# A change to a kernel

A Trainium2 kernel in raw Bass. Each change is traced through the code before it is run; then its result is given, and at the end why.

## The inputs

The reference program's inputs, by name, type and shape:

~~~text
x: float32 [32, 128, 128]
ctx_1024: float32 [32, 128, 128]
mask_BxS2_bf1: bool [32, 128]
mask_BxS_ik0: int32 [32, 128]
L0_xattn_Wq: float32 [128, 128]
L0_xattn_bq: float32 [128]
L0_xattn_Wk: float32 [128, 128]
L0_xattn_bk: float32 [128]
L0_xattn_Wv: float32 [128, 128]
L0_xattn_bv: float32 [128]
L0_xattn_Wo: float32 [128, 128]
L0_xattn_bo: float32 [128]
L0_ffn_w_gate: float32 [128, 8]
L0_ffn_w1: float32 [8, 128, 512]
L0_ffn_w2: float32 [8, 512, 128]
L1_xattn_Wq: float32 [128, 1024]
L1_xattn_Wkv: float32 [128, 2048]
L1_xattn_Wout: float32 [1024, 128]
L1_xattn_bout: float32 [128]
L1_ffn_w1: float32 [128, 512]
L1_ffn_b1: float32 [512]
L1_ffn_w2: float32 [512, 128]
L1_ffn_b2: float32 [128]
~~~

## The kernel

This version passes the check below. Parts that the changes do not touch are left out, as marked.

~~~python
import concourse.bass as bass
from concourse import mybir
from contextlib import ExitStack
FP32 = mybir.dt.float32
FP32R = mybir.dt.float32r
BF16 = mybir.dt.bfloat16
U8 = mybir.dt.uint8
U32 = mybir.dt.uint32
I32 = mybir.dt.int32
ALU = mybir.AluOpType
ACT = mybir.ActivationFunctionType
AXX = mybir.AxisListType.X
NB = 32
P = 128
NH = 16
G = 4
NU = NH // G
DH0 = P // NH
DH1 = 64
INNER = NH * DH1
PAIRS = INNER // P
NE = 8
# ... lines 23 to 28 stand in the diff
FILL1 = 1e6
def bf16_parts(value):
    import numpy as np
    parts, rest = [], np.float32(value)
    for _ in range(3):
        bits = np.array([rest], np.float32).view(np.uint32)
        part = ((bits + 0x7FFF + ((bits >> 16) & 1)) & 0xFFFF0000).astype(np.uint32).view(np.float32)[0]
        parts.append(float(part))
        rest = np.float32(rest - part)
    return parts
def over_steps(engine, step, first, last, ahead, behind=2):
    loop_start = (behind + 1) // 2
    loop_end = (NB - 1 - ahead) // 2
    for n in range(first, 2 * loop_start):
        step(n, n % 2)
    with engine.Fori(loop_start, loop_end) as i:
        step(i * 2, 0)
        step(i * 2 + 1, 1)
    for n in range(2 * loop_end, last + 1):
        step(n, n % 2)
def exists(m):
    return not isinstance(m, int) or 0 <= m < NB
def loads(m, p):
    return 8 * (m - p) + 16
def is_first(n):
    return isinstance(n, int) and n == -1
def wait(engine, semaphore, value):
    if isinstance(value, int) and value <= 0:
        return
    engine.wait_ge(semaphore, value)
def build(nc, x, ctx_in, mask_keys, mask_queries, wq0, bq0, wk0, bk0, wv0, bv0, wo0, bo0,
          gate_w, moe_w1, moe_w2, wq1, wkv1, wout1, bout1, ffn_w1, ffn_b1, ffn_w2, ffn_b2, out, c_dram, xs, ys):
    ctx = ExitStack()
    with ctx:
        def sb(name, shape, dt=FP32):
            return ctx.enter_context(nc.sbuf_tensor(name, shape, dt))
# ... lines 65 to 67 left out
        bank = [ctx.enter_context(nc.psum_tensor(f"bank{i}", [P, 512], FP32)) for i in range(8)]
        S_BANK, T_BANK = bank[0:2], bank[2:4]
        M_BANK, M2_BANK = bank[7], bank[5]
        ident = sb("ident", [P, P])
        identb = sb("identb", [P, P], BF16)
        ones3 = sb("ones3", [3, P], BF16)
        one1 = sb("one1", [1, 1])
        ones_row = sb("ones_row", [3, 512], BF16)
# ... lines 76 to 81 stand in the diff
        X = sb("X", [P, NB, P])
        nat0 = sb("nat0", [P, 4, P])
        wqk_rep = sb("wqk_rep", [P, 2, NU, P])
# ... lines 85 to 95 left out
        mq_i = sb("mq_i", [NB, P], I32)
# ... lines 97 to 106 left out
        gw = sb("gw", [P, NE])
        w1 = sb("w1", [P, NE, HC * P])
        w2 = sb("w2", [P, NE, HC, P])
# ... lines 110 to 114 left out
        veps = sb("veps", [P, 3, 1])
        rstd = sb("rstd", [P, 3, 1])
# ... lines 117 to 119 left out
        QF = sb("QF", [P, 2, NU, P])
        HF = sb("HF", [P, 2, NU, P])
        QS = sb("QS", [P, 2, NU, P], FP32R)
# ... lines 123 to 129 stand in the diff
        nmx = sb("nmx", [P, 2, NH])
        den = sb("den", [P, 2, NH])
        rden = sb("rden", [P, 2, NH])
        PR = sb("PR", [P, NU, G * P])
        PT = sb("PT", [P, 2, G * P])
# ... lines 135 to 145 stand in the diff
        egap = sb("egap", [P, NB])
# ... lines 147 to 152 stand in the diff
        gidx = sb("gidx", [P, 2, 2], U32)
        GY = QF[:, 0, :, :].rearrange("p (a i) s -> p a i s", a=2)
        acc = QF[:, 1, 0:2, :]
# ... lines 156 to 160 left out
        def wait_apart(engine, *counts):
            counts = [(s, v if isinstance(v, int) else engine.to_reg(v)) for s, v in counts]
            engine.wait_ge(const_ready, 1)
            for s, v in counts:
                wait(engine, s, v)
        def names(prefix, words):
            return {w: sem(f"{prefix}_{w}") for w in words.split()}
# ... lines 168 to 174 stand in the diff
        block = ctx.enter_context(nc.Block())
        x_v = x.rearrange("b s d -> s b d")
        flat_mask = mask_keys.rearrange("b s -> (b s)")
        def norm_dve_stats(dve, s, prev_x, m, p):
            if prev_x is not None:
                wait(dve, prev_x, m + 1)
            nc.vector.bn_stats(stats[:, p, :], X[:, m, :]).then_inc(s["stat"], 1)
            wait_apart(dve, (s["stat"], m + 1), (s["rstd"], m - 1))
            nc.vector.bn_aggr(mv[:, p, :], stats[:, p, :]).then_inc(s["var"], 1)
        def norm_pool(pool, s, m, p):
            p = 2 if s is d or s is rt else p
            wait_apart(pool, (s["var"], m + 1))
            nc.gpsimd.tensor_scalar(veps[:, p, :], mv[:, p, 1:2], EPS, None, ALU.add).then_inc(s["veps"], 1)
            wait(pool, s["veps"], m + 1)
            wait(pool, s["xn"], m if s is d or s is rt else m - 1)
            nc.gpsimd.tensor_tensor(rstd[:, p, :], veps[:, p, :], expo[:], ALU.pow).then_inc(s["rstd"], 1)
        def norm_dve_apply(dve, s, m, p):
            wait(dve, s["rstd"], m + 1)
            wait(dve, s["tr"], m - 1)
            nc.vector.tensor_scalar(XN[:, p, :], X[:, m, :], mv[:, p, 0:1], rstd[:, p, :],
                                    ALU.subtract, ALU.mult).then_inc(s["xn"], 1)
        def norm_alone_stats(dve, s, prev, m):
            wait_apart(dve, (prev, m + 1))
            nc.vector.bn_stats(stats[:, 2, :], X[:, bass.ds(m, 1), :].rearrange("p o d -> p (o d)")).then_inc(s["stat"], 1)
            wait_apart(dve, (s["stat"], m + 1), (s["rstd"], m))
            nc.vector.bn_aggr(mv[:, 2, :], stats[:, 2, :]).then_inc(s["var"], 1)
        def norm_alone_apply(dve, s, m):
            wait(dve, s["rstd"], m + 1)
            wait(dve, s["tr"], m)
            if s is rt:
                wait(dve, s["kept"], m)
            nc.vector.tensor_scalar(XND[:], X[:, bass.ds(m, 1), :].rearrange("p o d -> p (o d)"), mv[:, 2, 0:1],
                                    rstd[:, 2, :], ALU.subtract, ALU.mult).then_inc(s["xn"], 1)
        def load_ctx(sp, s, m, p):
            wait(sp, s["tr"], m - 1)
            sp.dma_start(CX[:, p, :], ctx_in[m]).then_inc(s[f"ctx{p}"], 16)
        def scale_pool(pool, s, m, p, g):
            wait(pool, s["rd"], NU * m + g + 1)
            unit = PR[:, g, :].rearrange("p (j k) -> p j k", j=G)
            nc.gpsimd.tensor_tensor(unit, unit, rden[:, p, G * g:G * g + G].unsqueeze(2).broadcast_to([P, G, P]),
                                    ALU.mult).then_inc(s["nm"], 1)
        def diagonal(p):
            first = VZ[:, p, :, 0:DH0]
            (row, (step, count), inner) = first.ap
            return bass.AP(first.tensor, first.offset, [row, [step + DH0, count], inner])
        def scaled_units(n, p):
            return [(n - 1, 1 - p, NU - 1)] + [(n, p, g) for g in range(NU - 1)]
        def slots(n, p):
# ... lines 223 to 230 stand in the diff
                sp.dma_start(nat0[:, i, :], src).then_inc(ld_w0, 16)
            sp.dma_start(mq_i[:], mask_queries).then_inc(ld_setup, 16)
            for i, src in enumerate((bv0, bo0, bout1, ffn_b2)):
                sp.dma_start(brow_f[0:1, i, 0, :], src.unsqueeze(0)).then_inc(ld_setup, 16)
            for j in range(G):
                for r in range(REPS):
                    rows = slice((j * REPS + r) * DH0, (j * REPS + r + 1) * DH0)
                    for i, src in enumerate((bq0, bk0)):
                        sp.dma_start(bqk[rows, i, :], src.rearrange("(g j d) -> j d g", g=NU, j=G)[j]).then_inc(ld_setup, 16)
# ... lines 240 to 246 left out
            def step0(n, p):
                if exists(n + 2):
                    load_ctx(sp, a, n + 2, p)
                if exists(n + 1):
                    m = n + 1
                    wait_apart(sp, (a["ks"], m + 1), (a["s"], NU * (m - 1)))
                    for j in range(G):
                        rows = slice(j * REPS * DH0, (j + 1) * REPS * DH0)
                        sp.dma_start(KBD[rows, 1 - p, :, j, :].bitcast(FP32), KS[rows, :, :].bitcast(FP32)).then_inc(a["bd"], 16)
            sp.wait_ge(c_ready, 1)
            sp.dma_start(c_dram, mq_b[:]).then_inc(c_stored, 16)
# ... lines 258 to 285 stand in the diff
                if exists(n - 2):
                    wait(sp, d["x"], n - 1)
                    sp.dma_start(out[n - 2], acc[:, p, :]).then_inc(out_stored[p], 16)
            over_steps(sp, step1, -2, NB + 1, 3)
            sp.wait_ge(out_stored[0], 8 * NB)
            sp.wait_ge(out_stored[1], 8 * NB)
        @block.gpsimd
        def _(pool):
            nc.gpsimd.memset(ident[:], 0.0).then_inc(pool_self, 1)
# ... lines 295 to 305 stand in the diff
            for k, low in ((0, (2, 3)), (1, (1, 3))):
                row = patt[0:1, 2 * k:2 * k + 2, :].rearrange("o k (j r d) -> o k j r d", j=G, r=REPS)
                for r in range(REPS):
                    nc.gpsimd.memset(row[:, 0, :, r, :], -1.0 if r in low else 1.0)
                    nc.gpsimd.memset(row[:, 1, :, r, :], 1.0 if r in low else 0.0)
            pool.wait_ge(pool_self, 2)
            nc.gpsimd.affine_select(out=upper[:], in_=upper[:], compare_op=ALU.is_gt, fill=0.0, base=0,
                                    pattern=[[1, P]], channel_multiplier=-1).then_inc(pool_self, 1)
            nc.gpsimd.affine_select(out=ident[:], in_=ident[:], compare_op=ALU.not_equal, fill=1.0, base=0,
                                    pattern=[[-1, P]], channel_multiplier=1).then_inc(pool_self, 1)
# ... lines 316 to 318 left out
            def step0(n, p):
                for k, (m, r, g) in enumerate(scaled_units(n, p)):
                    if exists(m):
                        scale_pool(pool, a, m, r, g)
                    if k == 0 and exists(n - 2):
# ... lines 324 to 340 stand in the diff
                for k, (m, r, g) in enumerate(scaled_units(n, p)):
                    if exists(m):
                        scale_pool(pool, c, m, r, g)
# ... lines 344 to 347 left out
                    if k == 2 and exists(n + 3):
                        g = n + 3
                        wait_apart(pool, (mix["done"], g - 1))
                        nc.gpsimd.tensor_copy(gidx[:, 1 - p, :].unsqueeze(2), slot[:, :, bass.ds(g, 1)]).then_inc(mix["idx"], 1)
                        wait_apart(pool, (mix["idx"], g + 1))
                        for i in range(2):
                            nc.gpsimd.indirect_dma_start(GY[:, 1 - p, i, :], None, ys,
                                                         bass.IndirectOffsetOnAxis(gidx[:, 1 - p, i:i + 1], 0)).then_inc(mix[f"g{1 - p}"], 16)
            over_steps(pool, step1, -3, NB + 1, 3)
        @block.scalar
        def _(act):
            for t, src in ((gw[:], gate_w), (w1[:], moe_w1.rearrange("e d h -> d e h")),
                           (w2[:], moe_w2.rearrange("e (c p) d -> p e c d", p=P)), (f1[:], ffn_w1),
                           (f2[:], ffn_w2.rearrange("(c p) d -> p c d", p=P)), (fb1[:], ffn_b1.rearrange("(c p) -> p c", p=P))):
                act.dma_start(t, src).then_inc(ld_ffn, 16)
            for t, src in ((nat1[:, 0, :], wq1), (nat1[:, 1, :], wkv1[:, 0:INNER]), (wv1[:], wkv1[:, INNER:]),
                           (wout[:], wout1.rearrange("(c p) d -> p c d", p=P))):
                act.dma_start(t, src).then_inc(ld_w1, 16)
            def read_xct(s, m, p, both, free_sem, free_count):
                M_BANK = M2_BANK if s is a else bank[7]
                act.wait_ge(s["tr"], m + 1)
                wait(act, free_sem, free_count)
                k = 2 if both else 1
                nc.scalar.activation(XCT[:, p, 0:k, :], M_BANK[:, 0:k * P].rearrange("p (k s) -> p k s", k=k),
                                     ACT.Copy).then_inc(s["xct"], 1)
            def exponentials(s, m, p, g):
                wait_apart(act, (s["mx"], NU * m + g + 1), (s["t"], NU * (m - 1) + g + 1))
                for j in range(G):
                    h = G * g + j
                    last = nc.scalar.activation(PR[:, g, j * P:(j + 1) * P], S_BANK[g % 2][:, j * P:(j + 1) * P], ACT.Exp,
                                                bias=nmx[:, p, h:h + 1], accum_out=den[:, p, h:h + 1])
                last.then_inc(s["e"], 1)
# ... lines 380 to 383 left out
            def step0(n, p):
# ... lines 385 to 387 left out
                if exists(n):
                    exponentials(a, n, p, 0)
                    exponentials(a, n, p, 1)
                if exists(n - 1):
                    read_PT(a, n - 1, 3)
                if exists(m):
                    act.wait_ge(a["q"], m + 1)
                    wait(act, a["qs"], m)
                    for g in range(NU):
                        last = nc.scalar.activation(QF[:, 0, g, :], bank[4][:, g * P:(g + 1) * P], ACT.Identity,
                                                    bias=bqk[:, 0, g:g + 1], scale=float(DH0) ** -0.5)
                    last.then_inc(a["qf"], 1)
# ... lines 400 to 411 stand in the diff
                if exists(m):
                    act.wait_ge(a["v0"], m + 1)
                    wait(act, a["pv"], NU * (m - 1))
                    nc.scalar.activation(diagonal(q), M_BANK[:, 0:P].rearrange("p (h d) -> p h d", h=NH),
                                         ACT.Copy).then_inc(a["vc"], 1)
# ... lines 417 to 429 stand in the diff
                    act.wait_ge(c["v"], 2 * m + half + 1)
                    wait(act, c["pv"], NU * (m - 1))
                    nc.scalar.activation(V1[:, q, 8 * half:8 * half + 8, :], bank[4][:].rearrange("p (h d) -> p h d", h=8),
                                         ACT.Copy).then_inc(c["vc"], 1)
# ... lines 434 to 440 left out
                if exists(n):
                    exponentials(c, n, p, 0)
                if exists(n - 1):
                    read_heads(0)
                if exists(n):
                    exponentials(c, n, p, 1)
                if exists(n - 1):
                    read_PT(c, n - 1, 3)
                if exists(n):
                    exponentials(c, n, p, 2)
                if exists(n - 1):
                    read_heads(1)
                if exists(n):
                    exponentials(c, n, p, 3)
# ... lines 455 to 460 left out
            over_steps(act, step1, -2, NB + 1, 3)
        @block.vector
        def _(dve):
            chain = [0]
            def link(ins):
                chain[0] += 1
                ins.then_inc(dve_self, 1)
                dve.wait_ge(dve_self, chain[0])
# ... lines 469 to 472 left out
            nc.vector.tensor_tensor(brow_b[:, :, 2, :], brow_f[:, 0:4, 1, :], brow_b[:, :, 1, :],
                                    ALU.subtract).then_inc(parts_ready, 1)
# ... lines 475 to 479 left out
            nc.vector.tensor_tensor(mq_b[:, 2, :], mq_f[:, 2, :], mq_b[:, 1, :], ALU.subtract).then_inc(c_ready, 1)
# ... lines 481 to 484 left out
            for i in range(2):
                src = bank[1][:, i * P:(i + 1) * P].rearrange("p (g j d) -> p g j d", g=NU, j=G)
                dst = wqk_rep[:, i, :, :].rearrange("p g (j r d) -> p g j r d", j=G, r=REPS)
# ... lines 488 to 498 left out
            for g in range(NU):
                dve.wait_ge(set_pe, 7 + g)
                even_odd = A[:, 8 * (g // 2):8 * (g // 2) + 8, :].rearrange("p (j o) s -> p o j s", o=2)
                nc.vector.tensor_scalar(even_odd[:, g % 2], bank[2 + g % 2][:].rearrange("p (j s) -> p j s", j=G),
                                        float(DH1) ** -0.5, None, ALU.mult).then_inc(set_copy, 1)
            SETUP_COPIES = 1 + 4 + NU
            dve.wait_ge(set_copy, SETUP_COPIES)
            link(nc.vector.memset(VZ[:], 0.0))
            dve.wait_ge(ld_x, 64)
            def row_max(s, m, p, g):
                dve.wait_ge(s["s"], NU * m + g + 1)
                nc.vector.tensor_reduce(nmx[:, p, G * g:G * g + G], S_BANK[g % 2][:].rearrange("p (j k) -> p j k", j=G),
                                        AXX, ALU.max, negate=True).then_inc(s["mx"], 1)
# ... lines 512 to 518 left out
            def step0(n, p):
# ... lines 520 to 530 left out
                if exists(m):
                    dve.wait_ge(a["k"], m + 1)
                    for g in range(NU):
                        last = nc.vector.scalar_tensor_tensor(QF[:, 1, g, :], bank[4][:, g * P:(g + 1) * P],
                                                              bqk[:, 1, g:g + 1], mk_bc[:, bass.ds(m * P, P)],
                                                              ALU.add, ALU.mult)
                    last.then_inc(a["kf"], 1)
# ... lines 538 to 547 stand in the diff
                                            ALU.mult).then_inc(a["hk"], 1)
                    dve.wait_ge(a["hk"], m + 1)
# ... lines 550 to 561 stand in the diff
                    nc.vector.tensor_copy(XDT[:], M_BANK[:, 0:P]).then_inc(rt["xct"], 1)
                if exists(m):
                    dve.wait_ge(a["hq"], m + 1)
                    wait(dve, a["s"], NU * (m - 1))
                    nc.vector.scalar_tensor_tensor(QS[:, q, :, :], QF[:, 0, :, :], pcol[:, 1:2], HF[:, 0, :, :],
                                                   ALU.mult, ALU.add).then_inc(a["qs"], 1)
# ... lines 568 to 570 left out
                if exists(n + 2):
                    norm_dve_apply(dve, a, n + 2, p)
                if exists(n - 1):
# ... lines 574 to 612 stand in the diff
            link(nc.vector.tensor_scalar(tiles[:, 1, 1:NE + 1], tiles[:, 0, 0:NE], 1.0, None, ALU.add))
            now, other, shift = 1, 2, 1
            while shift < NE + 1:
                nc.vector.tensor_copy(tiles[:, other, 0:shift], tiles[:, now, 0:shift])
                link(nc.vector.tensor_tensor(tiles[:, other, shift:], tiles[:, now, shift:], tiles[:, now, 0:NE + 1 - shift], ALU.add))
# ... lines 618 to 633 stand in the diff
            with dve.Fori(0, total) as t:
                dve.wait_ge(b["tr"], t + 2)
                dve.wait_ge(b["h1"], t + 1)
                nc.vector.tensor_copy(XT.rearrange("p h s -> p (h s)"), bank[2][:, 0:TILE]).then_inc(b["xt"], 1)
                for k in range(2):
                    dve.wait_ge(b[f"y{k}"], t + 1)
                    dve.wait_ge(b["st"], t * 16)
                    nc.vector.tensor_copy(YB[:, k, :], bank[4 + k][:, 0:P]).then_inc(b[f"yc{k}"], 1)
            def step1(n, p):
# ... lines 643 to 654 left out
                if exists(n + 2):
                    g = n + 2
                    dve.wait_ge(mix[f"g{p}"], 2 * loads(g, p))
                    xrow = X[:, bass.ds(g, 1), :].rearrange("p o d -> p (o d)")
                def add_experts(i, done):
                    nc.vector.scalar_tensor_tensor(xrow, GY[:, p, i, :], gate[:, i, bass.ds(n + 2, 1)], xrow,
                                                   ALU.mult, ALU.add).then_inc(mix[done], 1)
# ... lines 662 to 680 left out
                if exists(n - 2):
                    dve.wait_ge(d["tr"], n - 1)
                    wait(dve, d["h"], n - 2)
                    nc.vector.tensor_copy(XDT[:], bank[7][:, 0:P]).then_inc(d["xct"], 1)
# ... lines 685 to 706 left out
                if exists(n - 2):
                    dve.wait_ge(d["y"], n - 1)
                    wait(dve, out_stored[p], loads(n - 4, p))
                    nc.vector.tensor_tensor(acc[:, p, :], bank[7][:, 0:P],
                                            X[:, bass.ds(n - 2, 1), :].rearrange("p o d -> p (o d)"),
                                            ALU.add).then_inc(d["x"], 1)
                if exists(n - 1):
                    dve.wait_ge(c["o"], n)
                    xrow = X[:, bass.ds(n - 1, 1), :].rearrange("p o d -> p (o d)")
                    nc.vector.tensor_tensor(xrow, bank[7][:, 0:P], xrow, ALU.add).then_inc(c["x"], 1)
            over_steps(dve, step1, -2, NB + 1, 3)
        @block.tensor
        def _(pe):
            mm = nc.tensor.matmul
# ... lines 721 to 736 left out
            for g in range(NU):
                pe.wait_ge(set_copy, 1 + 4 + max(0, g - 1))
                for j in range(G):
                    h = 8 * (g // 2) + 2 * j + g % 2
                    rows = slice(DH1 * (h % 2), DH1 * (h % 2 + 1))
# ... lines 742 to 747 left out
            def transpose_in(s, m, p, both, m_free, m_count):
                M_BANK = M2_BANK if s is a else bank[7]
                pe.wait_ge(s["xn"], m + 1)
                if both:
                    pe.wait_ge(s[f"ctx{p}"], loads(m, p))
                wait(pe, m_free, m_count)
                last = nc.tensor.transpose(M_BANK[:, 0:P], XN[:, p, :], ident[:])
                if both:
                    last = nc.tensor.transpose(M_BANK[:, P:2 * P], CX[:, p, :], ident[:])
                last.then_inc(s["tr"], 1)
# ... lines 758 to 763 left out
            def step0(n, p):
                q, m = 1 - p, n + 1
                def scores(m, p, g):
# ... lines 767 to 770 left out
                    mm(S_BANK[g % 2][:].rearrange("p (j k) -> p j k", j=G), ones3[:],
                       mk_rows[:, bass.ds(m * P, P)].unsqueeze(1).broadcast_to([3, G, P]), start=True, stop=False,
                       skip_group_check=True)
                    mm(S_BANK[g % 2][:], QS[:, p, g, :], KBD[:, p, g, :, :].rearrange("p j s -> p (j s)"),
                       start=False, stop=True, skip_group_check=True).then_inc(a["s"], 1)
                def values(m, p, g):
                    wait(pe, a[f"pt{g % 2}"], 2 * m + g // 2 + 1)
                    if g == 0:
                        pe.wait_ge(a["vc"], m + 1)
                        wait(pe, a["oT"], m)
                    for j in range(G):
                        h = G * g + j
                        last = mm(bank[6][:, 0:P], VZ[:, p, h, :], PT[:, g % 2, j * P:(j + 1) * P],
                                  start=(h == 0), stop=(h == NH - 1))
                    last.then_inc(a["pv"], 1)
                def project(i, name, free_sem, free_count):
                    pe.wait_ge(a["xct"], m + 1)
                    wait(pe, free_sem, free_count)
                    for g in range(NU):
                        last = mm(bank[4][:, g * P:(g + 1) * P], wqk_rep[:, i, g, :], XCT[:, q, i, :], start=True, stop=True)
                    last.then_inc(a[name], 1)
                for k, (scored, turned, used) in enumerate(slots(n, p)):
                    if exists(scored[0]):
# ... lines 794 to 803 stand in the diff
                        wait(pe, *((rt["xct"], n - 1) if exists(n - 2) else (a["vc"], m)))
                        mm(M_BANK[:, 0:P], XCT[:, q, 1, :], wv0T[:], start=True, stop=False)
                        mm(M_BANK[:, 0:P], ones3[:], brow[:, 0, :], start=False, stop=True).then_inc(a["v0"], 1)
                    if k == 2 and exists(n - 2):
                        wait(pe, rt["xn"], n - 1)
                        wait(pe, *((rt["lgc"], n - 2) if exists(n - 3) else (a["vc"], m)))
                        nc.tensor.transpose(M_BANK[:, 0:P], XND[:], ident[:]).then_inc(rt["tr"], 1)
# ... lines 811 to 816 left out
                    if k == 3 and exists(n - 1):
                        wait(pe, a["oT"], n)
                        if exists(m):
                            pe.wait_ge(a["xct"], m + 1)
                        else:
# ... lines 822 to 837 stand in the diff
                with pe.Fori(starts[e], starts[e + 1]) as t:
                    pe.wait_ge(b["xt"], t + 1)
                    for k in range(2):
                        pe.wait_ge(b[f"hr{k}"], t)
                        for i in range(HC):
                            last = mm(bank[k][:, i * P:(i + 1) * P], w1[:, e, i * P:(i + 1) * P], XT[:, k, :], start=True, stop=True)
                        last.then_inc(b[f"h{k}"], 1)
                    transpose_tile(t + 1)
                    for k in range(2):
                        pe.wait_ge(b[f"hr{k}"], t + 1)
                        pe.wait_ge(b[f"yc{k}"], t)
                        for i in range(HC):
                            last = mm(bank[4 + k][:, 0:P], H[:, k, i, :], w2[:, e, i, :], start=(i == 0), stop=(i == HC - 1))
                        last.then_inc(b[f"y{k}"], 1)
            total = starts[NE]
            pe.wait_ge(c_loaded, 16)
            def step1(n, p):
                q, m = 1 - p, n + 1
                def project_v(half):
                    if half:
                        pe.wait_ge(c["vc"], 2 * m + 1)
                    else:
                        pe.wait_ge(c["yc"], NU * (m + 1))
                    mm(bank[4][:], XCT[:, q, 1, :], wv1[:, 512 * half:512 * half + 512], start=True, stop=True).then_inc(c["v"], 1)
                def project_y(g):
                    if g == 0:
                        pe.wait_ge(c["xct"], m + 1)
                        wait(pe, c["vc"], 2 * m)
# ... lines 866 to 869 left out
                    for j in range(G):
                        last = mm(bank[4][:, j * P:(j + 1) * P], A[:, G * g + j, :], XCT[:, q, 0, :], start=True, stop=True)
# ... lines 872 to 880 left out
                def values(m, p, g):
                    wait(pe, c[f"pt{g % 2}"], 2 * m + g // 2 + 1)
                    if g == 0:
                        pe.wait_ge(c["vc"], 2 * m + 2)
                    if g % 2 == 0:
                        wait(pe, c["oT"], 2 * (m - 1) + g // 2 + 1)
                    for j in range(G):
                        h = G * g + j
                        rows = slice(DH1 * (j % 2), DH1 * (j % 2 + 1))
# ... lines 890 to 893 left out
                for k, (scored, turned, used) in enumerate(slots(n, p)):
                    if exists(scored[0]):
                        scores(*scored)
                    if k == 0 and exists(m):
                        if is_first(n):
                            pe.wait_ge(b["yc1"], total)
                            pe.wait_ge(b["xt"], total + 1)
# ... lines 901 to 905 left out
                    if k == 2 and exists(n - 2):
                        wait(pe, d["xct"], n - 1)
                        if exists(m):
                            pe.wait_ge(c["yc"], NU * m + 3)
                        else:
                            pe.wait_ge(c["vc"], 2 * NB)
# ... lines 912 to 919 left out
                    if k == 1 and exists(n - 2):
                        wait(pe, d["xn"], n - 1)
                        if exists(m):
                            pe.wait_ge(c["xct"], m + 1)
                        else:
                            wait(pe, c["x"], min(n - 1, NB))
                        nc.tensor.transpose(bank[7][:, 0:P], XND[:], ident[:]).then_inc(d["tr"], 1)
                    if k == 3 and exists(n - 2):
                        wait(pe, d["hr"], n - 1)
                        wait(pe, d["xct"], n - 1)
                        for kk in range(HC):
                            mm(bank[7][:, 0:P], H[:, 0, kk, :], f2[:, kk, :], start=(kk == 0), stop=False)
                        mm(bank[7][:, 0:P], ones3[:], brow[:, 3, :], start=False, stop=True).then_inc(d["y"], 1)
# ... lines 933 to 938 left out
                    if k == 3 and exists(n - 1):
# ... lines 940 to 942 left out
                        elif exists(m):
                            pe.wait_ge(c["xct"], m + 1)
                        for kk in range(PAIRS):
                            mm(bank[7][:, 0:P], OT[:, q, kk, :], wout[:, kk, :], start=(kk == 0), stop=False)
                        mm(bank[7][:, 0:P], ones3[:], brow[:, 2, :], start=False, stop=True).then_inc(c["o"], 1)
                    if k == 3 and exists(m):
                        project_v(1)
            over_steps(pe, step1, -2, NB + 1, 3)
# ... lines 951 to 953 left out
def kernel(**inputs):
# ... lines 955 to 958 left out
    arrays, args = {}, []
    for name in _INS:
        a = _np.ascontiguousarray(inputs[name])
        arrays[f"in_{name}_dram"] = a
# ... lines 963 to 970 stand in the diff
~~~

## The check

Each version is built for the chip and then run in the instruction-level simulator with its race detector on. The run must end, and the outputs must be finite and agree with the reference within bounds. A version can fail by a data race, a semaphore race, a deadlock, NaN or inf, wrong values, a read of memory that it has not written, or a refusal by the build. The simulator fills memory that was never written with NaN and refuses most reads of bytes that still belong to an earlier tile.

## Change 1, to the kernel above

~~~diff
--- before.py
+++ after.py
@@ -23,6 +23,7 @@
 HC = 4
 REPS = 4
 TILE = 2 * P
+REGION = NB * P + TILE
 MAX_TILES = 2 * NB * P // TILE + NE
 EPS = 1e-5
 FILL0 = 1e8
@@ -76,6 +77,7 @@
         expo = sb("expo", [P, 1])
         iota_e = sb("iota_e", [P, NE])
         iota_t = sb("iota_t", [P, NB - 1])
+        region = sb("region", [P, NE])
         upper = sb("upper", [P, P], BF16)
         onesb = sb("onesb", [P, P], BF16)
         zero = sb("zero", [P, P])
@@ -123,7 +125,7 @@
         KS = sb("KS", [P, NU, P], FP32R)
         KBD = sb("KBD", [P, 2, NU, G, P], FP32R)
         wide = sb("wide", [P, 2 * 2 * PAIRS, P])
-        XNB = wide[:, 0:NB, :]
+        XK = wide[:, 0:2, :]
         V1 = wide[:, 0:2 * PAIRS, :].rearrange("p (a k) s -> p a (k s)", a=2).rearrange("p a (h d) -> p a h d", h=NH)
         OT = wide[:, 2 * PAIRS:, :].rearrange("p (a k) s -> p a k s", a=2)
         OT0 = sb("OT0", [P, 2, P])
@@ -135,11 +137,17 @@
         XND = sb("XND", [P, P])
         XDT = sb("XDT", [P, P])
         H = sb("H", [P, 2, HC, P])
-        LG = sb("LG", [P, NB, NE])
-        route = [t[:].rearrange("p a g s -> p (a g s)").rearrange("p (w n e) -> p w n e", w=4, n=NB)[:, w]
-                 for t in (QF, HF) for w in range(4)]
-        hot = route[0:2]
-        chosen = sb("chosen", [P, NB, NE], BF16)
+        lgs = sb("lgs", [P, NE])
+        top8 = sb("top8", [P, 8])
+        topi = sb("topi", [P, 8], U32)
+        hot1 = sb("hot1", [P, 2, NE])
+        chosen = sb("chosen", [P, NE], BF16)
+        next_row = sb("next_row", [P, NE])
+        place = sb("place", [P, NE])
+        picked = sb("picked", [P, 2, NE])
+        scat_idx = sb("scat_idx", [P, 2, 2], U32)
+        route = [HF[:].rearrange("p a g s -> p (a g s)").rearrange("p (w n e) -> p w n e", w=4, n=NB)[:, w]
+                 for w in range(4)]
         topv = sb("topv", [P, 2, NB])
         tope = sb("tope", [P, 2, NB])
         gap = sb("gap", [P, NB])
@@ -147,6 +155,8 @@
         gate = sb("gate", [P, 2, NB])
         tiles = sb("tiles", [P, 4, NE + 1])
         tile_start = sb("tile_start", [P, NE + 1], I32)
+        fill_row = sb("fill_row", [P, NE], I32)
+        row_shift = sb("row_shift", [P, NE], I32)
         slot_f = sb("slot_f", [P, 2, NB])
         slot = sb("slot", [P, 2, NB], U32)
         XL, XT, YB = (PR[:, k, 0:TILE].rearrange("p (h s) -> p h s", h=2) for k in range(3))
@@ -168,7 +178,8 @@
         common = "stat var veps rstd xn ctx0 ctx1 tr xct "
         a = names("a", common + "q k v0 qf kf hq hk vc qs bd ks s mx e rd nm t pt0 pt1 pv oT o x")
         c = names("c", common + "v vc y yc s mx e rd nm t pt0 pt1 pv oT o x")
-        rt = names("rt", "stat var veps rstd xn kept tr xct lg lgc zeroed counted counts placed gap egap scattered")
+        rt = names("rt", "stat var veps rstd xn kept tr xct lg lgc top8 topi tope hot chosen cnt place next picked slots "
+                         "placed sc0 sc1 zeroed tiles final gap egap")
         b = names("b", "xl tr xt h0 h1 hr0 hr1 y0 y1 yc0 yc1 st")
         mix = names("mix", "idx g0 g1 first done")
         d = names("d", "stat var veps rstd xn tr xct h hr y x")
@@ -223,8 +234,6 @@
             q = 1 - p
             return [((n, p, k), (n - 1, q, k + 2) if k < 2 else (n, p, k - 2), (n - 1, q, k + 1) if k < 3 else (n, p, 0))
                     for k in range(NU)]
-        ZERO_BLOCKS = 12
-        ZERO_DMAS = 2 * (MAX_TILES + 2) // ZERO_BLOCKS + 1
         @block.sync
         def _(sp):
             for src, i in ((wq0, 0), (wk0, 1), (wv0, 2), (wo0, 3)):
@@ -258,28 +267,28 @@
             sp.wait_ge(c_stored, 16)
             sp.dma_start(c_rows[:].rearrange("r (b s) -> r b s", b=NB), c_dram.rearrange("b r s -> r b s")).then_inc(c_loaded, 16)
             sp.wait_ge(bd_zeroed, 1)
-            zero_rows = xs.rearrange("(k p) d -> p k d", p=P)
-            for k in range(0, 2 * (MAX_TILES + 2), ZERO_BLOCKS):
-                sp.dma_start(zero_rows[:, k:k + ZERO_BLOCKS, :],
-                             zero[:].unsqueeze(1).broadcast_to([P, ZERO_BLOCKS, P])).then_inc(rt["zeroed"], 16)
             sp.dma_start(ys[2 * NB * P:, :].rearrange("(k p) d -> p k d", p=P),
                          zero[:].unsqueeze(1).broadcast_to([P, 2 * NE, P])).then_inc(rt["zeroed"], 16)
             over_steps(sp, step0, -2, NB, 2)
-            def load_tile(t):
-                sp.dma_start(XL, xs[bass.ds(t * TILE, TILE), :].rearrange("(p h) d -> p h d", h=2)).then_inc(b["xl"], 16)
-            sp.wait_ge(rt["placed"], 1)
-            total = sp.value_load(tile_start[0:1, NE:NE + 1], min_val=NE, max_val=MAX_TILES)
-            sp.wait_ge(rt["scattered"], 2 * NB * 16)
-            load_tile(0)
-            sp.wait_ge(b["tr"], 1)
-            load_tile(1)
-            with sp.Fori(0, total) as t:
-                sp.wait_ge(b["tr"], t + 2)
-                load_tile(t + 2)
-                sp.wait_ge(b["yc0"], t + 1)
-                sp.wait_ge(b["yc1"], t + 1)
-                sp.dma_start(ys[bass.ds(t * TILE, TILE), :].rearrange("(p h) d -> p h d", h=2), YB).then_inc(b["st"], 16)
-            wait_apart(sp, (b["st"], total * 16), (b["xl"], total * 16 + 32))
+            sp.wait_ge(rt["tiles"], 1)
+            starts = [sp.value_load(tile_start[0:1, e:e + 1], min_val=0, max_val=MAX_TILES) for e in range(NE + 1)]
+            for e in range(NE):
+                fill = sp.value_load(fill_row[0:1, e:e + 1], min_val=e * REGION, max_val=e * REGION + NB * P)
+                sp.dma_start(xs[bass.ds(fill, TILE), :].rearrange("(k p) d -> p k d", p=P),
+                             zero[:].unsqueeze(1).broadcast_to([P, 2, P])).then_inc(rt["zeroed"], 16)
+            sp.wait_ge(rt["sc0"], NB * 16)
+            sp.wait_ge(rt["sc1"], NB * 16)
+            sp.wait_ge(rt["zeroed"], (NE + 1) * 16)
+            for e in range(NE):
+                shift = sp.value_load(row_shift[0:1, e:e + 1], min_val=0, max_val=e * REGION)
+                with sp.Fori(starts[e], starts[e + 1]) as t:
+                    row = nc.s_assert_within(t * TILE + shift, e * REGION, e * REGION + NB * P)
+                    wait_apart(sp, (b["tr"], t))
+                    sp.dma_start(XL, xs[bass.ds(row, TILE), :].rearrange("(p h) d -> p h d", h=2)).then_inc(b["xl"], 16)
+            total = starts[NE]
+            wait_apart(sp, (b["tr"], total))
+            sp.dma_start(XL, xs[0:TILE, :].rearrange("(p h) d -> p h d", h=2)).then_inc(b["xl"], 16)
+            wait_apart(sp, (b["xl"], total * 16 + 16))
             def step1(n, p):
                 if exists(n + 2):
                     load_ctx(sp, c, n + 2, p)
@@ -295,11 +304,13 @@
             nc.gpsimd.memset(ones_row[:], 1.0)
             nc.gpsimd.memset(ones3[:], 1.0)
             nc.gpsimd.memset(expo[:], -0.5)
-            nc.gpsimd.iota(iota_e[:], [[1, NE]], base=-NE, channel_multiplier=0, allow_small_or_imprecise_dtypes=True)
+            nc.gpsimd.iota(iota_e[:], [[1, NE]], base=0, channel_multiplier=0, allow_small_or_imprecise_dtypes=True)
             nc.gpsimd.iota(iota_t[:], [[TILE, NB - 1]], base=TILE, channel_multiplier=0, allow_small_or_imprecise_dtypes=True)
             nc.gpsimd.memset(onesb[:], 1.0)
             nc.gpsimd.memset(upper[:], 1.0).then_inc(pool_self, 1)
             nc.gpsimd.memset(zero[:], 0.0)
+            nc.gpsimd.iota(next_row[:], [[REGION, NE]], base=0, channel_multiplier=0, allow_small_or_imprecise_dtypes=True)
+            nc.gpsimd.iota(region[:], [[REGION, NE]], base=0, channel_multiplier=0, allow_small_or_imprecise_dtypes=True)
             for k in range(3):
                 nc.gpsimd.memset(patt[0:1, 4, k:k + 1], bf16_parts(FILL0)[k])
             nc.gpsimd.memset(patt[0:1, 4, 3:], 0.0)
@@ -324,17 +335,16 @@
                         norm_pool(pool, rt, n - 2, p)
                     if k == 0 and exists(n + 2):
                         norm_pool(pool, a, n + 2, p)
-                    if k == 2 and exists(n - 2):
-                        wait_apart(pool, (rt["xn"], n - 1))
-                        nc.gpsimd.tensor_copy(XNB[:, bass.ds(n - 2, 1), :].rearrange("p o d -> p (o d)"), XND[:]).then_inc(rt["kept"], 1)
-            over_steps(pool, step0, -2, NB + 2, 2, 3)
-            pool.wait_ge(rt["placed"], 1)
-            pool.wait_ge(rt["kept"], NB)
-            pool.wait_ge(rt["zeroed"], 16 * ZERO_DMAS)
-            for n in range(NB):
-                for k in range(2):
-                    nc.gpsimd.indirect_dma_start(xs, bass.IndirectOffsetOnAxis(slot[:, k, n:n + 1], 0), XNB[:, n, :],
-                                                 None).then_inc(rt["scattered"], 16)
+                    if k == 1 and exists(n - 4):
+                        for i in range(2):
+                            wait_apart(pool, (rt["placed"], n - 3), (rt["kept"], n - 3))
+                            nc.gpsimd.indirect_dma_start(xs, bass.IndirectOffsetOnAxis(scat_idx[:, p, i:i + 1], 0), XK[:, p, :],
+                                                         None).then_inc(rt[f"sc{p}"], 16)
+                    if k == 3 and exists(n - 2):
+                        wait_apart(pool, (rt["xn"], n - 1), *([(rt[f"sc{p}"], 2 * loads(n - 4, p))] if exists(n - 4) else []))
+                        nc.gpsimd.tensor_copy(XK[:, p, :], XND[:]).then_inc(rt["kept"], 1)
+            over_steps(pool, step0, -2, NB + 3, 2, 4)
+            pool.wait_ge(rt["final"], 1)
             total = pool.value_load(tile_start[0:1, NE:NE + 1], min_val=NE, max_val=MAX_TILES)
             wait_apart(pool, (b["st"], total * 16))
             def step1(n, p):
@@ -400,12 +410,12 @@
                     act.wait_ge(a["qf"], m + 1)
                     nc.scalar.activation(HF[:, 0, :, :].bitcast(FP32R), QF[:, 0, :, :], ACT.Copy,
                                          scale=pcol[:, 0:1]).then_inc(a["hq"], 1)
-                if exists(n):
-                    exponentials(a, n, p, 2)
                 if exists(n - 1):
                     act.wait_ge(a["pv"], NU * n)
                     wait(act, a["o"], n - 2)
                     nc.scalar.activation(OT0[:, q, :], bank[6][:, 0:P], ACT.Copy).then_inc(a["oT"], 1)
+                if exists(n):
+                    exponentials(a, n, p, 2)
                 if exists(n):
                     exponentials(a, n, p, 3)
                     read_PT(a, n, 1)
@@ -417,13 +427,17 @@
             over_steps(act, step0, -2, NB, 2)
             act.wait_ge(rt["gap"], 1)
             nc.scalar.activation(egap[:], gap[:], ACT.Exp).then_inc(rt["egap"], 1)
-            act.wait_ge(rt["placed"], 1)
+            act.wait_ge(rt["tiles"], 1)
+            act.wait_ge(rt["zeroed"], (NE + 1) * 16)
             total = act.value_load(tile_start[0:1, NE:NE + 1], min_val=NE, max_val=MAX_TILES)
             with act.Fori(0, total) as t:
                 for k in range(2):
                     act.wait_ge(b[f"h{k}"], t + 1)
                     act.wait_ge(b[f"y{k}"], t)
                     nc.scalar.activation(H[:, k, :, :].rearrange("p c s -> p (c s)"), bank[k][:], ACT.Relu).then_inc(b[f"hr{k}"], 1)
+                act.wait_ge(b["yc0"], t + 1)
+                act.wait_ge(b["yc1"], t + 1)
+                act.dma_start(ys[bass.ds(t * TILE, TILE), :].rearrange("(p h) d -> p h d", h=2), YB).then_inc(b["st"], 16)
             def step1(n, p):
                 q, m = 1 - p, n + 1
                 def read_v(half):
@@ -538,10 +552,13 @@
                 if exists(n):
                     row_max(a, n, p, 1)
                     sums_reciprocal(a, n, p, 0)
-                if exists(n - 3):
-                    dve.wait_ge(rt["lg"], n - 2)
-                    nc.vector.tensor_copy(LG[:, bass.ds(n - 3, 1), :].rearrange("p o e -> p (o e)"),
-                                          M_BANK[:, 0:NE]).then_inc(rt["lgc"], 1)
+                if exists(n - 4):
+                    dve.wait_ge(rt["cnt"], n - 3)
+                    nc.vector.tensor_tensor(place[:], M_BANK[:, 0:NE], next_row[:], ALU.add).then_inc(rt["place"], 1)
+                    wait(dve, rt["place"], n - 3)
+                    nc.vector.tensor_tensor(next_row[:], M_BANK[:, NE:2 * NE], next_row[:], ALU.add).then_inc(rt["next"], 1)
+                    nc.vector.tensor_tensor(picked[:], hot1[:], place[:].unsqueeze(1).broadcast_to([P, 2, NE]),
+                                            ALU.mult).then_inc(rt["picked"], 1)
                 if exists(m):
                     dve.wait_ge(a["kf"], m + 1)
                     nc.vector.tensor_scalar(HF[:, 1, :, :].bitcast(FP32R), QF[:, 1, :, :], pcol[:, 2:3], None,
@@ -550,12 +567,42 @@
                     wait(dve, a["bd"], 16 * G * m)
                     nc.vector.scalar_tensor_tensor(KS[:], QF[:, 1, :, :], pcol[:, 3:4], HF[:, 1, :, :],
                                                    ALU.mult, ALU.add).then_inc(a["ks"], 1)
+                if exists(n - 3):
+                    dve.wait_ge(rt["lg"], n - 2)
+                    nc.vector.tensor_copy(lgs[:], M_BANK[:, 0:NE]).then_inc(rt["lgc"], 1)
+                if exists(n - 4):
+                    wait(dve, rt["picked"], n - 3)
+                    nc.vector.tensor_reduce(slot_f[:, :, bass.ds(n - 4, 1)].rearrange("p k o -> p (k o)"), picked[:], AXX,
+                                            ALU.add).then_inc(rt["slots"], 1)
+                if exists(n - 3):
+                    wait_apart(dve, (rt["lgc"], n - 2))
+                    nc.vector.max(top8[:], lgs[:]).then_inc(rt["top8"], 1)
+                if exists(n - 4):
+                    wait_apart(dve, (rt["slots"], n - 3), (rt[f"sc{p}"], 2 * loads(n - 6, p) if exists(n - 6) else 0))
+                    nc.vector.tensor_copy(scat_idx[:, p, :].unsqueeze(2), slot_f[:, :, bass.ds(n - 4, 1)]).then_inc(rt["placed"], 1)
+                if exists(n - 3):
+                    wait_apart(dve, (rt["top8"], n - 2))
+                    nc.vector.max_index(topi[:], top8[:], lgs[:]).then_inc(rt["topi"], 1)
+                    nc.vector.tensor_copy(topv[:, :, bass.ds(n - 3, 1)], top8[:, 0:2].unsqueeze(2))
                 if exists(n - 2):
                     norm_alone_apply(dve, rt, n - 2)
                 if exists(n):
                     row_max(a, n, p, 2)
+                if exists(n - 3):
+                    wait_apart(dve, (rt["topi"], n - 2))
+                    nc.vector.tensor_copy(tope[:, :, bass.ds(n - 3, 1)], topi[:, 0:2].unsqueeze(2)).then_inc(rt["tope"], 1)
+                if exists(n):
                     sums_reciprocal(a, n, p, 1)
+                if exists(n - 3):
+                    wait(dve, rt["tope"], n - 2)
+                    nc.vector.tensor_tensor(hot1[:], iota_e[:].unsqueeze(1).broadcast_to([P, 2, NE]),
+                                            tope[:, :, bass.ds(n - 3, 1)].broadcast_to([P, 2, NE]), ALU.is_equal).then_inc(rt["hot"], 1)
+                if exists(n):
                     read_PT(a, n, 0)
+                if exists(n - 3):
+                    wait(dve, rt["hot"], n - 2)
+                    wait(dve, rt["cnt"], n - 3)
+                    nc.vector.tensor_tensor(chosen[:], hot1[:, 0, :], hot1[:, 1, :], ALU.add).then_inc(rt["chosen"], 1)
                 if exists(n - 2):
                     dve.wait_ge(rt["tr"], n - 1)
                     wait(dve, rt["lg"], n - 2)
@@ -574,39 +621,16 @@
                     dve.wait_ge(a["o"], n)
                     xrow = X[:, bass.ds(n - 1, 1), :].rearrange("p o d -> p (o d)")
                     nc.vector.tensor_tensor(xrow, M2_BANK[:, 0:P], xrow, ALU.add).then_inc(a["x"], 1)
-            over_steps(dve, step0, -2, NB + 2, 2, 3)
-            dve.wait_ge(rt["lgc"], NB)
+            over_steps(dve, step0, -2, NB + 3, 2, 4)
+            dve.wait_ge(rt["slots"], NB)
+            dve.wait_ge(rt["next"], NB)
             dve.wait_ge(a["x"], NB)
             e_axis = iota_e[:].unsqueeze(1).broadcast_to([P, NB, NE])
-            def by_item(t):
-                return t.unsqueeze(2).broadcast_to([P, NB, NE])
-            logits = LG[:]
-            for k in range(2):
-                link(nc.vector.tensor_reduce(topv[:, k, :], logits, AXX, ALU.max))
-                link(nc.vector.tensor_tensor(route[2], logits, by_item(topv[:, k, :]), ALU.is_equal))
-                link(nc.vector.scalar_tensor_tensor(route[3], route[2], -float(NE), e_axis, ALU.mult, ALU.add))
-                link(nc.vector.tensor_reduce(tope[:, k, :], route[3], AXX, ALU.min))
-                link(nc.vector.tensor_scalar(tope[:, k, :], tope[:, k, :], float(NE), None, ALU.add))
-                link(nc.vector.tensor_tensor(hot[k], e_axis, by_item(tope[:, k, :]), ALU.is_equal))
-                if k == 0:
-                    link(nc.vector.scalar_tensor_tensor(route[4], hot[0], -3e38, LG[:], ALU.mult, ALU.add))
-                    logits = route[4]
-            nc.vector.tensor_tensor(chosen[:], hot[0], hot[1], ALU.add).then_inc(rt["counted"], 1)
+            nc.vector.tensor_copy(fill_row[:], next_row[:])
             nc.vector.tensor_tensor(gap[:], topv[:, 1, :], topv[:, 0, :], ALU.subtract).then_inc(rt["gap"], 1)
-            dve.wait_ge(rt["counts"], 1)
-            before = bank[3][:, 0:NB * NE].rearrange("p (n e) -> p n e", n=NB)
-            link(nc.vector.tensor_copy(route[4], bank[3][:, NB * NE:].rearrange("p (n e) -> p n e", n=NB)))
-            link(nc.vector.tensor_tensor(route[6], before, route[4], ALU.subtract))
-            src, dst = route[4], route[5]
-            shift = 1
-            while shift < NB:
-                nc.vector.tensor_copy(dst[:, 0:shift, :], src[:, 0:shift, :])
-                link(nc.vector.tensor_tensor(dst[:, shift:, :], src[:, shift:, :], src[:, 0:NB - shift, :], ALU.add))
-                src, dst, shift = dst, src, 2 * shift
-            total_e = src[:, NB - 1, :]
-            link(nc.vector.tensor_tensor(route[7], route[6], src, ALU.add))
+            link(nc.vector.tensor_tensor(place[:], next_row[:], region[:], ALU.subtract))
             span = route[3].rearrange("p n e -> p e n")[:, :, 0:NB - 1]
-            link(nc.vector.tensor_tensor(span, total_e.unsqueeze(2).broadcast_to([P, NE, NB - 1]),
+            link(nc.vector.tensor_tensor(span, place[:].unsqueeze(2).broadcast_to([P, NE, NB - 1]),
                                          iota_t[:].unsqueeze(1).broadcast_to([P, NE, NB - 1]), ALU.is_gt))
             link(nc.vector.tensor_reduce(tiles[:, 0, 0:NE], span, AXX, ALU.add))
             link(nc.vector.memset(tiles[:, 1:3, :], 0.0))
@@ -618,16 +642,19 @@
                 now, other, shift = other, now, 2 * shift
             nc.vector.tensor_copy(tile_start[:], tiles[:, now, :])
             link(nc.vector.tensor_scalar(tiles[:, 3, :], tiles[:, now, :], float(TILE), None, ALU.mult))
-            link(nc.vector.tensor_tensor(route[6], route[7], tiles[:, 3, 0:NE].unsqueeze(1).broadcast_to([P, NB, NE]), ALU.add))
+            link(nc.vector.tensor_tensor(place[:], region[:], tiles[:, 3, 0:NE], ALU.subtract))
+            nc.vector.tensor_copy(row_shift[:], place[:]).then_inc(rt["tiles"], 1)
             for k in range(2):
-                link(nc.vector.tensor_tensor(route[4 + k], route[6], hot[k], ALU.mult))
-                link(nc.vector.tensor_reduce(slot_f[:, k, :], route[4 + k], AXX, ALU.add))
-            nc.vector.tensor_copy(slot[:], slot_f[:]).then_inc(rt["placed"], 1)
+                link(nc.vector.tensor_tensor(route[0], e_axis, tope[:, k, :].unsqueeze(2).broadcast_to([P, NB, NE]), ALU.is_equal))
+                link(nc.vector.tensor_tensor(route[1], route[0], place[:].unsqueeze(1).broadcast_to([P, NB, NE]), ALU.mult))
+                link(nc.vector.tensor_reduce(route[2][:, :, k], route[1], AXX, ALU.add))
+                link(nc.vector.tensor_tensor(slot_f[:, k, :], slot_f[:, k, :], route[2][:, :, k], ALU.subtract))
+            nc.vector.tensor_copy(slot[:], slot_f[:]).then_inc(rt["final"], 1)
             dve.wait_ge(rt["egap"], 1)
             link(nc.vector.tensor_scalar(gap[:], egap[:], 1.0, None, ALU.add))
             link(nc.vector.reciprocal(gate[:, 0, :], gap[:]))
             link(nc.vector.tensor_tensor(gate[:, 1, :], gate[:, 0, :], egap[:], ALU.mult))
-            dve.wait_ge(rt["placed"], 1)
+            dve.wait_ge(rt["tiles"], 1)
             total = dve.value_load(tile_start[0:1, NE:NE + 1], min_val=NE, max_val=MAX_TILES)
             dve.wait_ge(b["tr"], 1)
             nc.vector.tensor_copy(XT.rearrange("p h s -> p (h s)"), bank[2][:, 0:TILE]).then_inc(b["xt"], 1)
@@ -794,10 +821,18 @@
                         scores(*scored)
                     if k == 1 and exists(n - 3):
                         wait(pe, rt["xct"], n - 2)
-                        wait(pe, a["vc"], min(m, NB) if isinstance(n, int) else m)
+                        wait(pe, *((rt["next"], n - 3) if exists(n - 4) else (a["vc"], min(m, NB))))
                         mm(M_BANK[:, 0:NE], XDT[:], gw[:], start=True, stop=True).then_inc(rt["lg"], 1)
                     if exists(turned[0]):
                         transpose_unit(a, turned[0], turned[2])
+                    if k == 0 and exists(n - 4):
+                        wait(pe, a["vc"], min(m, NB) if isinstance(n, int) else m)
+                        if isinstance(n, int) and n >= NB:
+                            pe.wait_ge(rt["xct"], min(n - 2, NB))
+                        wait(pe, rt["lgc"], n - 3)
+                        wait(pe, rt["chosen"], n - 3)
+                        mm(M_BANK[:, 0:NE], upper[:], chosen[:], start=True, stop=True)
+                        mm(M_BANK[:, NE:2 * NE], onesb[:], chosen[:], start=True, stop=True).then_inc(rt["cnt"], 1)
                     if k == 0 and exists(m):
                         transpose_in(a, m, q, True, *((a["xct"], m) if isinstance(n, int) and n < 2 else (a["x"], n - 1)))
                     if k == 3 and exists(m):
@@ -822,16 +857,13 @@
                             wait(pe, a["x"], n - 1)
                         mm(M2_BANK[:, 0:P], OT0[:, q, :], wo0T[:], start=True, stop=False)
                         mm(M2_BANK[:, 0:P], ones3[:], brow[:, 1, :], start=False, stop=True).then_inc(a["o"], 1)
-            over_steps(pe, step0, -2, NB + 2, 2, 3)
-            pe.wait_ge(rt["counted"], 1)
-            mm(bank[3][:, 0:NB * NE], upper[:], chosen[:].rearrange("p n e -> p (n e)"), start=True, stop=True)
-            mm(bank[3][:, NB * NE:], onesb[:], chosen[:].rearrange("p n e -> p (n e)"), start=True, stop=True).then_inc(rt["counts"], 1)
+            over_steps(pe, step0, -2, NB + 3, 2, 4)
             def transpose_tile(t):
                 pe.wait_ge(b["xl"], t * 16 + 16)
                 for k in range(2):
                     last = nc.tensor.transpose(bank[2][:, k * P:(k + 1) * P], XL[:, k, :], ident[:])
                 last.then_inc(b["tr"], 1)
-            pe.wait_ge(rt["placed"], 1)
+            pe.wait_ge(rt["tiles"], 1)
             starts = [pe.value_load(tile_start[0:1, e:e + 1], min_val=0, max_val=MAX_TILES) for e in range(NE + 1)]
             transpose_tile(0)
             for e in range(NE):
@@ -963,8 +995,8 @@
         args.append(nc.dram_tensor(f"in_{name}_dram", a.shape, mybir.dt.from_np(a.dtype), kind="ExternalInput").ap())
     args.append(nc.dram_tensor("out_0_dram", (NB, P, P), FP32, kind="ExternalOutput").ap())
     args.append(nc.dram_tensor("query_mask_parts", (NB, 3, P), BF16, kind="Internal").ap())
-    for name, count in (("expert_inputs", MAX_TILES + 2), ("expert_outputs", MAX_TILES)):
-        args.append(nc.dram_tensor(name, (count * TILE, P), FP32, kind="Internal").ap())
+    for name, rows in (("expert_inputs", NE * REGION), ("expert_outputs", MAX_TILES * TILE)):
+        args.append(nc.dram_tensor(name, (rows, P), FP32, kind="Internal").ap())
     build(nc, *args)
     r = _run(nc, [arrays], core_ids=[0])
     return r.results[0]["out_0_dram"]
~~~

### Trace

1. Hunks in order.
- Constants: `REGION` = 32*128+256 = 4352. New `region`.
- `XNB` (32 slots) becomes `XK` (2). `LG` goes; `lgs, top8, topi, hot1, next_row, place, picked, scat_idx` arrive, `chosen` shrinks to `[P, NE]`, and `route` has four views, all of HF.
- New `fill_row`, `row_shift`; `rt` semaphores change.
- SP: xs zeroing becomes eight fills, XL loads run per expert, and the ys store leaves.
- Pool: iotas; scatter inside step0; steps run to NB+3.
- ACT: `oT` moves before `exponentials(..., 2)`; ys store enters.
- DVE: routing per item on bank 7, shorter tail.
- PE: `cnt` matmuls on bank 7 per item.
- DRAM: xs has 8*4352 rows.

2. Do loop bounds fit? `over_steps(..., NB + 3, 2, 4)`: loop_start = 2, loop_end = 14. Unrolled n = -2..3, loop n = 4..27, unrolled 28..35. `exists(n - 4)` is true in the loop, with item 0 at n=4 and item 31 at n=35. The `n - 6` term exists symbolically at n=4: `2 * loads(-2, 0)` = 2*(−16+16) = 0; n=5 with p=1 also gives 0. Both are harmless.

3. XK and scat_idx reuse. Item j is kept at step j+2 and scattered at step j+4, same parity. At n=6, k=1 scatters item 2 from `XK[:, 0]`; k=3 waits `rt["sc0"]` for `2 * loads(2, 0)` = 64, both DMAs of items 0 and 2, before item 4 is copied. DVE rewrites `scat_idx[:, 0]` at n=6 after `2 * loads(0, 0)` = 32. Each wait needs every increment issued so far, so partial completions of two DMAs cannot satisfy it. Final counts: 16 items*2*16 = 512 = `NB * 16` per parity.

4. Bank 7 in step n, PE order: cnt(n-4), lg(n-3), rt tr(n-2), v0(n+1). Cnt waits `a["vc"]` >= n+1, which covers v0 of item n from step n-1. Lg waits `rt["next"]` >= n-3, after both DVE reads. Tr waits `lgc` >= n-2. V0 waits `rt["xct"]` >= n-1. At n=3, lg waits vc >= 4 instead. In the tail at n=32, no v0 was issued at step 31, so the last user is tr of item 29: `min(n - 2, NB)` = 30 covers it. At n=34 xct >= 32 covers item 31's tr; at n=35 `lgc` >= 32 covers lg of item 31. No two engines overlap on the bank. Both cnt matmuls use start=True on disjoint columns, and nothing accumulates; the Trainium skill's PSUM page says the second clears bits, not data.

5. DVE hazards. The VectorE page says a same-engine read after write needs a semaphore. `lgs` to max waits lgc; top8 to max_index waits top8; `topi` to tope waits topi; hot waits tope; chosen waits hot. `place` is waited before picked and before next_row is overwritten. Is next_row's write waited before the next place? `next` is followed by picked, and the same queue waits `rt["picked"]`; this engine is FIFO and the later completion covers it, as do lg's chain and `lg` wait. The `topv` copy lacks an increment but precedes the waited tope. `hot1` for n-3 is rewritten after picked was waited; chosen's earlier read is behind `cnt`.

6. Can it deadlock? DVE order: row_max(1), recip(0), cnt wait, place/next, ks, lg wait, slots, placed, xn. PE gives scores(1) before lg, so row_max(1) does not depend on next. Cnt needs only chosen of step n-1 and vc of step n-1. Pool's scatter at k=1 follows scaling of (n,0) and waits placed, which DVE reaches before needing anything later from Pool. `norm_alone_apply` wants kept >= n-2, done at Pool step n-1 k=3 after scaling (n-1,2). The reciprocal for that unit is in left-out lines, as is the position of `project(1, "k")`. DVE waits `a["k"]` before place, so that projection must precede the lg wait in PE; the deciding lines are left out.

7. ACT's moved oT waits `a["pv"]` >= 4n, completed by values(n-1,3) at PE k=2. That needs PT unit 3 of item n-1, read by ACT earlier in this step. PE's tr at k=2 waits xn, which DVE issues before row_max(2). Scores(2) need e of unit 0. None of these needs exponentials(2), so the move closes no printed cycle.

8. Routing arithmetic. `upper` is strict, giving rank among earlier partitions, plus `next_row` starting at e*4352. Maximum 34816 is exact in FP32. `iota_e` base 0 matches topi. tiles: count thresholds 256, 512, ... plus one; count 256 gives 1, 257 gives 2. `row_shift` = e*4352 − start*256; start <= 16e (two chosen experts differ, so each count is at most 4096), so it is at least 256e, within min_val=0. Row = e*REGION + (t−start)*256, at most +3840 against bound +4096. Final slot = slot_f − (region − start*256) = start*256 + rank, matching the ys row.

9. Are all xs rows read also written? Expert e reads up to max(256, ceil(count/256)*256), at most count+256, and the fill covers count..count+255. The dummy last load reads xs[0:256]; a count of zero is filled too. Fills and scatters touch disjoint rows and may be in flight together; SP waits sc0, sc1 and `zeroed` >= 144 = (8+1)*16 before any load.

10. Single XL. Load t waits `b["tr"]` >= t; PE transpose t waits xl 16t+16; total+1 of each. ACT's ys DMA waits yc0, yc1 >= t+1, and DVE rewrites YB after `b["st"]` >= 16t. The last store is covered by Pool's `total * 16` wait; gathers follow it, and c exponentials overwriting PR[:,2] descend from the gathered X. The ys zeroing is ordered by ACT's zeroed wait.

11. Tail and legality. `fill_row` and `tile_start` precede `rt["tiles"]` on DVE's queue. HF views are free after `a["x"]` = NB. `max` on 8 values and a U32 index output look regular. `slot_f[...].rearrange("p k o -> p (k o)")` merges a stride-32 dim with a size-1 dim; whether the builder accepts it is not shown. SP now loads 25 values into registers; the Trainium skill gives no register limit. Semaphores: rt 28, a 32, c 25, b 12, mix 5, d 11 = 113 plus a few others, below the 256 on the core, of which some are reserved. `next_row` and `region` are written by Pool in setup; the const_ready increment is in left-out lines.

12. Weighing: no printed line yields a fault. Remaining risk is a cycle through the left-out projection position, then a build refusal on the merged view or SP registers. The riskiest new access is cnt on bank 7, closed by `wait(pe, a["vc"], ...)` before it and `rt["next"]` after it. The forecast is a pass.

Verdict before the run: it passes the check (chance of passing: 77 in 100).

### Result

The version passed the check.

## Why change 1 passed

A near version failed with a data race:

~~~text
RaceCondition: Single-core race (core 0)
READ(wide) without proper synchronization with prior op WRITE(wide) which is Pool instruction #388, but this READ is only synchronized with Pool instructions through #385. The current op is SDMA packets on SWDGE queue 0 (qPoolDynamic) engines 0,1,2,3,4,5,6,7,8,9,10,11,12,13,14,15 (#62 on engine 0).
Prior Instruction I-1151 :  PL TensorCopy wait:S[rt_sc1]>=480 out=[dt.float32@wide_set+128:[[4096, 128], [1, 128]]] in=[dt.float32@XND_set:[[128, 128], [1, 128]]]  update:S[rt_kept]++1
[cut]
~~~

From that version to this one:

~~~diff
--- before.py
+++ after.py
@@ -338,5 +338,5 @@
                     if k == 1 and exists(n - 4):
                         for i in range(2):
-                            wait_apart(pool, (rt["placed"], n - 3))
+                            wait_apart(pool, (rt["placed"], n - 3), (rt["kept"], n - 3))
                             nc.gpsimd.indirect_dma_start(xs, bass.IndirectOffsetOnAxis(scat_idx[:, p, i:i + 1], 0), XK[:, p, :],
                                                          None).then_inc(rt[f"sc{p}"], 16)
~~~

The easiest place to break is the scatter's read of `XK[:, p, :]`, which the Pool `tensor_copy` fills two steps earlier. `(rt["kept"], n - 3)` orders the two: at n=35 it needs 32, the count raised by item 31's copy.

The near version lacked only that term. Its message names the pair: the copy waiting `S[rt_sc1]>=480` and a later SWDGE read of `wide`. 480 = 2*loads(29, 1), so n=33, item 31, and `wide_set+128` is `XK[:, 1]`.

Items 0 to 30 were covered indirectly. For item j, `placed` follows the previous step's `norm_alone_apply` for item j+1, which waits `kept` >= j+1. Item 32 does not exist, so nothing carries item 31's copy to `placed`.

The message supplies the deciding rule: a SWDGE read must be synchronized with the Pool write; queue position did not count. The GPSIMD page agrees: completion gates what waits on the semaphore, not the next Pool instruction. The old kernel had `pool.wait_ge(rt["kept"], NB)` before its scatters. The near version on a chip: not run.

The trace in hindsight. The forecast was right, but the deciding wait was never closed. Step 3 checked only reuse of `XK` and `scat_idx` (`sc0`, `sc1`). It said item j is "kept at step j+2 and scattered at step j+4" and quoted no `kept` wait. Step 12 named `cnt` on bank 7 as riskiest; the near failure lies at the scatter.

Step 6 is false in "Cnt needs only chosen of step n-1 and vc of step n-1": it also waits `rt["lgc"]` >= n-3, and from n=32 on `rt["xct"]`. The recounted 64, 144, 25, 113, 512 and tail counts hold.

The pass settles the doubts over the merged `slot_f` view, SP's registers and a cycle. Steps 6 and 11 rested on left-out lines, step 10's PR[:,2] chain partly on a guess.

To carry over. When a scatter moves from after the loop into a double-buffered loop, check the wait for the filled buffer as well as the wait for reuse. Do so at the last item, where a cover borrowed from the next item's work is gone.
